# A change to a kernel

A Trainium2 kernel in raw Bass. Each change is traced through the code before it is run; then its result is given, and at the end why.

## The inputs

From the reference program:

~~~python
kernel_name = 'mk_dlrm_tower_d1_rec_r8_c0af91'
~~~

The reference program's inputs, by name, type and shape:

~~~text
dense_ctx: float32 [1024, 16]
ids: int32 [1024, 39]
tbl_0: float32 [1000, 16]
tbl_1: float32 [12500, 16]
tbl_2: float32 [1250, 16]
tbl_3: float32 [12500, 16]
tbl_4: float32 [12500, 16]
tbl_5: float32 [125000, 16]
tbl_6: float32 [1250, 16]
tbl_7: float32 [1000, 16]
tbl_8: float32 [1000, 16]
tbl_9: float32 [1250, 16]
tbl_10: float32 [12500, 16]
tbl_11: float32 [1000, 16]
tbl_12: float32 [125000, 16]
tbl_13: float32 [1000, 16]
tbl_14: float32 [12500, 16]
tbl_15: float32 [1000, 16]
tbl_16: float32 [12500, 16]
tbl_17: float32 [12500, 16]
tbl_18: float32 [12500, 16]
tbl_19: float32 [1000, 16]
tbl_20: float32 [125000, 16]
tbl_21: float32 [1250, 16]
tbl_22: float32 [12500, 16]
tbl_23: float32 [12500, 16]
tbl_24: float32 [125000, 16]
tbl_25: float32 [1250, 16]
tbl_26: float32 [12500, 16]
tbl_27: float32 [12500, 16]
tbl_28: float32 [125000, 16]
tbl_29: float32 [125000, 16]
tbl_30: float32 [12500, 16]
tbl_31: float32 [1000, 16]
tbl_32: float32 [1250, 16]
tbl_33: float32 [1250, 16]
tbl_34: float32 [12500, 16]
tbl_35: float32 [12500, 16]
tbl_36: float32 [12500, 16]
tbl_37: float32 [1250, 16]
tbl_38: float32 [12500, 16]
W_top1: float32 [272, 512]
b_top1: float32 [512]
W_top2: float32 [512, 256]
b_top2: float32 [256]
W_top3: float32 [256, 1]
L0_rec_W1: float32 [128, 39, 39]
L0_rec_b1: float32 [128]
L0_rec_W2: float32 [128, 128, 39]
L0_rec_b2: float32 [128]
~~~

## The kernel

This version passes the check below.

~~~python
from contextlib import ExitStack
import numpy as np
import concourse.bass as bass
from concourse import mybir
F32 = mybir.dt.float32
F32R = mybir.dt.float32r
BF16 = mybir.dt.bfloat16
I32 = mybir.dt.int32
ALU = mybir.AluOpType
ACT = mybir.ActivationFunctionType
AX = mybir.AxisListType
P = 128
B, M, D = 1024, 39, 16
S = 128
NCTX, N1, N2 = 16, 512, 256
DC = 4
CH = DC * P
TILES = B // P
CPT = D // DC
CHUNKS = TILES * CPT
PARTS = 3
KP = 3
NF = 7
NK = M // 2 + 1
ML, HL = 4, 32
NG = S // HL
NJ = 10
NSPREAD = 1 + NF + NJ
F_ROWS = [M * min(KP, NK - KP * t) for t in range(NF)]
J_ROWS = [HL * min(ML, M - ML * j) for j in range(NJ)]
WHOLE, BY_DVE, BY_POOL = "whole", "dve", "pool"
F_MODE = [[WHOLE] * NF] * CPT
J_MODE = [[WHOLE] * NJ] * CPT
SEQ = [("T", 0), ("J", 0), ("A", 0), ("F", 0), ("J", 1), ("F", 1), ("J", 2), ("F", 2),
       ("J", 3), ("F", 3), ("J", 4), ("F", 4), ("J", 5), ("F", 5), ("J", 6), ("F", 6),
       ("X1", 0), ("J", 7), ("J", 8), ("J", 9), ("X2", 0)]
NS = len(SEQ)
MLP_AT = {7: 1, 11: 2, 15: 3}
SPREAD_AHEAD = 4
SUB_LAG = 2
X_LAG = 2
ACC_LAG = 3
GATHER_SHARE = {3: range(0, 11), 0: range(11, 22), 1: range(22, 33), 2: range(33, 39)}
PARTS_AT = 14
Z_RING, H_RING = 4, 2
def spread_matrices():
    sel = np.zeros((PARTS * M, NSPREAD, P), np.float32)
    for part in range(PARTS):
        for k in range(KP):
            for h in range(M):
                sel[part * M + h, 0, k * M + h] = 1.0
                for t in range(NF):
                    if KP * t + k < NK:
                        sel[part * M + (h + KP * t + k) % M, 1 + t, k * M + h] = 1.0
        for j in range(NJ):
            for m in range(ML):
                if ML * j + m < M:
                    sel[part * M + ML * j + m, 1 + NF + j, m * HL:(m + 1) * HL] = 1.0
    return sel
def pair_weights(w1):
    w1 = np.asarray(w1)
    ahead = np.zeros((P, NF, S), w1.dtype)
    back = np.zeros((P, NF, S), w1.dtype)
    for t in range(NF):
        for k in range(KP * t, min(KP * t + KP, NK)):
            for h in range(M):
                p = (k - KP * t) * M + h
                ahead[p, t] = w1[:, h, (h + k) % M]
                if k:
                    back[p, t] = w1[:, (h + k) % M, h]
    return ahead, back
def cross_weights(w2):
    w2 = np.asarray(w2)
    out = np.zeros((ML, HL, NJ, NG, S), w2.dtype)
    for j in range(NJ):
        for m in range(ML):
            if ML * j + m < M:
                out[m, :, j] = w2[:, :, ML * j + m].T.reshape(NG, HL, S).transpose(1, 0, 2)
    return out.reshape(P, NJ, NG, S)
def build(nc, dram, tables, out):
    f_split = any(m != WHOLE for row in F_MODE for m in row)
    j_split = any(m != WHOLE for row in J_MODE for m in row)
    with ExitStack() as ctx:
        def sb(name, shape, dt=F32):
            return ctx.enter_context(nc.sbuf_tensor(name, shape, dt))
        def ps(name, shape, dt=F32):
            return ctx.enter_context(nc.psum_tensor(name, shape, dt))
        def sem(name):
            return ctx.enter_context(nc.semaphore(name))
        w2 = sb("w2", [P, NJ, NG, S])
        w2h = sb("w2h", [P, NJ, NG, S], F32R) if j_split else None
        w2l = sb("w2l", [P, NJ, NG, S], F32R) if j_split else None
        w1 = sb("w1", [P, NF, S])
        w1h = sb("w1h", [P, NF, S], F32R) if f_split else None
        w1l = sb("w1l", [P, NF, S], F32R) if f_split else None
        spread = sb("spread", [P, NSPREAD, P], BF16)
        wt1 = sb("wt1", [P, 3, N1])
        wt2 = sb("wt2", [P, N1 // P, N2])
        wt3 = sb("wt3", [P, N2 // P])
        bias1 = sb("bias1", [P, 1])
        bias2 = sb("bias2", [P, 1])
        biast1 = sb("biast1", [P, N1 // P])
        biast2 = sb("biast2", [P, N2 // P])
        ident = sb("ident", [P, P], BF16)
        ctx_t = sb("ctx_t", [P, P])
        idx = sb("idx", [P, M], I32)
        emb = sb("emb", [P, M * D])
        rest = sb("rest", [P, M * D])
        embp = sb("embp", [P, PARTS, M * D], BF16)
        e_t = sb("e_t", [P, 2, CH], BF16)
        a_sb = sb("a_sb", [P, 2, CH])
        zf = sb("zf", [P, Z_RING, CH])
        zfh = sb("zfh", [P, H_RING, CH], F32R) if f_split else None
        zfl = sb("zfl", [P, H_RING, CH], F32R) if f_split else None
        zj = sb("zj", [P, Z_RING, NG, CH])
        zjh = sb("zjh", [P, H_RING, NG, CH], F32R) if j_split else None
        zjl = sb("zjl", [P, H_RING, NG, CH], F32R) if j_split else None
        x1 = sb("x1", [P, 2, CH])
        x1r = sb("x1r", [P, 2, NG, CH])
        x2 = sb("x2", [P, 2, CH])
        acc1 = sb("acc1", [P, CH])
        acc2 = sb("acc2", [P, CH])
        p1 = sb("p1", [P, P])
        p2 = sb("p2", [P, P])
        h1 = sb("h1", [P, N1 // P, P])
        h2 = sb("h2", [P, N2 // P, P])
        y = sb("y", [P, 1])
        w1_back = zj[:, 0, :, :].rearrange("p g n -> p (g n)")[:, 0:NF * S]
        spread_f = zj[:, 1:3, :, :].rearrange("p r g n -> p (r g n)")[0:PARTS * M, 0:NSPREAD * P]
        ident_f = x1[:, 0, 0:P]
        bank_f = ps("bank_f", [P, 2, CH])
        bank_j = ps("bank_j", [P, 2, CH])
        l1_acc = ps("l1_acc", [P, CH])
        l2_acc = ps("l2_acc", [P, 2, CH])
        misc = ps("misc", [P, CH])
        misc_t = misc[:, :].bitcast(BF16)
        in_w2, in_w1, in_small = sem("in_w2"), sem("in_w1"), sem("in_small")
        in_spread, in_ident = sem("in_spread"), sem("in_ident")
        in_idx, in_ctx, in_emb = sem("in_idx"), sem("in_ctx"), sem("in_emb")
        gather_begun, out_done = sem("gather_begun"), sem("out_done")
        spread_ready, w1_summed = sem("spread_ready"), sem("w1_summed")
        w_rounded, w_ready = sem("w_rounded"), sem("w_ready")
        parts_step, parts_done = sem("parts_step"), sem("parts_done")
        transposed, et_ready = sem("transposed"), sem("et_ready")
        f_spread, j_spread, a_copied = sem("f_spread"), sem("j_spread"), sem("a_copied")
        f_made, j_made = sem("f_made"), sem("j_made")
        f_rounded, j_rounded = sem("f_rounded"), sem("j_rounded")
        f_sub = {BY_DVE: sem("f_sub_dve"), BY_POOL: sem("f_sub_pool")}
        j_sub = {BY_DVE: sem("j_sub_dve"), BY_POOL: sem("j_sub_pool")}
        f_used, j_used = sem("f_used"), sem("j_used")
        x1_done, x2_done, x1_spread = sem("x1_done"), sem("x2_done"), sem("x1_spread")
        acc1_done, acc2_done = sem("acc1_done"), sem("acc2_done")
        p1_done, p2_done = sem("p1_done"), sem("p2_done")
        mlp_mm, mlp_act = sem("mlp_mm"), sem("mlp_act")
        def upto(i, q, per_chunk, t=0):
            return i * (CPT * per_chunk) + (q * per_chunk + t)
        def split_upto(modes, kinds, i, q, t):
            n = len(modes[0])
            row = [m in kinds for r in modes for m in r]
            k = q * n + t
            while k < 0:
                i, k = i - 1, k + CPT * n
            while k > CPT * n:
                i, k = i + 1, k - CPT * n
            return i * sum(row) + sum(row[:k])
        def wait(eng, s, value):
            if isinstance(value, int) and value <= 0:
                return
            eng.wait_ge(s, value)
        class Work:
            def __init__(self, modes, made, rounded, sub, used, z, zh, zl):
                self.modes, self.n = modes, len(modes[0])
                self.made, self.rounded, self.sub, self.used = made, rounded, sub, used
                self.z, self.zh, self.zl = z, zh, zl
            def mode(self, q, t):
                k = (q * self.n + t) % (CPT * self.n)
                return self.modes[k // self.n][k % self.n]
            def slot(self, q, t, ring):
                return (q * self.n + t) % ring
            def z_free(self, eng, i, q, t):
                u = t - Z_RING
                mode = self.mode(q, u)
                if mode == WHOLE:
                    wait(eng, self.used, upto(i, q, self.n, u + 1))
                else:
                    wait(eng, self.rounded, split_upto(self.modes, (BY_DVE, BY_POOL), i, q, u + 1))
                    wait(eng, self.sub[mode], split_upto(self.modes, (mode,), i, q, u + 1))
            def part_free(self, eng, i, q, t):
                wait(eng, self.used, upto(i, q, self.n, t - H_RING + 1))
        F = Work(F_MODE, f_made, f_rounded, f_sub, f_used, zf, zfh, zfl)
        J = Work(J_MODE, j_made, j_rounded, j_sub, j_used, zj, zjh, zjl)
        def has(kind, c):
            if c is None:
                return True
            return 0 <= c < CHUNKS if kind in ("J", "X2") else 0 <= c + 1 < CHUNKS
        def item(i, q, c, k):
            dq = k // NS
            kind, t = SEQ[k % NS]
            if not has(kind, None if c is None else c + dq):
                return None
            q += dq
            return kind, t, i, q if kind in ("J", "X2") else q + 1
        LOOP_TILES = TILES - 2
        def run(eng, step):
            step(0, -1, -1)
            step(0, 0, 0)
            step(0, 1, 1)
            with eng.Fori(0, LOOP_TILES) as i:
                for q in range(2, CPT + 2):
                    step(i, q, None)
            for c in range(CPT * LOOP_TILES + 2, CHUNKS + 1):
                step(c // CPT, c % CPT, c)
        def norm(i, q):
            return i + q // CPT, q % CPT
        block = ctx.enter_context(nc.Block())
        @block.sync
        def _(sp):
            sp.dma_start(idx[:, :], dram["ids"][0:P, :]).then_inc(in_idx, 16)
            sp.dma_start(spread_f, dram["spread"]).then_inc(in_spread, 16)
            sp.dma_start(ident_f, dram["ident"]).then_inc(in_ident, 16)
            sp.dma_start(w1[:, :, :], dram["w1_ahead"]).then_inc(in_w1, 16)
            sp.dma_start(w1_back, dram["w1_back"].rearrange("p t s -> p (t s)")).then_inc(in_w1, 16)
            sp.dma_start(w2[:, :, :, :], dram["w2"]).then_inc(in_w2, 16)
            sp.dma_start(wt1[:, 0:2, :], dram["W_top1"][0:2 * S, :].rearrange("(k p) n -> p k n", p=P)
                         ).then_inc(in_small, 16)
            sp.dma_start(wt1[0:NCTX, 2, :], dram["W_top1"][2 * S:, :]).then_inc(in_small, 16)
            sp.dma_start(wt2[:, :, :], dram["W_top2"].rearrange("(k p) n -> p k n", p=P)).then_inc(in_small, 16)
            for dst, name in ((wt3, "W_top3"), (bias1, "b1"), (bias2, "b2"), (biast1, "b_top1"),
                              (biast2, "b_top2")):
                sp.dma_start(dst[:, :], dram[name]).then_inc(in_small, 16)
            def step(i, q, c):
                tile, cq = norm(i, q)
                if cq == CPT - 1 and (c is None or tile + 2 < TILES):
                    rows = bass.ds((tile + 2) * P, P)
                    wait(sp, in_emb, (tile + 2) * (16 * M))
                    sp.dma_start(idx[:, :], dram["ids"][rows, :]).then_inc(in_idx, 16)
                if cq == 0 and (c is None or c > 0):
                    store(tile - 1)
                for k in range(NS):
                    it = item(i, q, c, k - X_LAG)
                    if it and it[0] == "X1":
                        spread_x1(it[2], it[3])
            def spread_x1(i, q):
                s = q % 2
                wait(sp, x1_done, upto(i, q, 1, 1))
                for r in range(ML):
                    for g in range(NG):
                        sp.dma_start(x1r[HL * r:HL * (r + 1), s, g, :], x1[HL * g:HL * (g + 1), s, :]
                                     ).then_inc(x1_spread, 16)
            def store(tile):
                row = tile * P
                wait(sp, mlp_mm, tile * 3)
                sp.dma_start(ctx_t[0:NCTX, :], dram["ctx_t"][:, bass.ds(row, P)]).then_inc(in_ctx, 16)
                sp.wait_ge(mlp_act, tile * 3 + 3)
                sp.dma_start(out[bass.ds(row, P), :], y[:, :]).then_inc(out_done, 16)
            run(sp, step)
            sp.wait_ge(out_done, 16 * TILES)
        @block.gpsimd
        def _(pool):
            def gather(tile, fields):
                for f in fields:
                    if f == 0:
                        wait(pool, parts_done, tile)
                        pool.wait_ge(in_idx, (tile + 1) * 16)
                        pool.sem_inc(gather_begun, 1)
                    nc.gpsimd.indirect_dma_start(
                        out=emb[:, f * D:(f + 1) * D], out_offset=None, in_=tables[f],
                        in_offset=bass.IndirectOffsetOnAxis(ap=idx[:, f:f + 1], axis=0),
                    ).then_inc(in_emb, 16)
            def subtract(w, t, i, q):
                if w.mode(q, t) != BY_POOL:
                    return
                w.part_free(pool, i, q, t)
                pool.wait_ge(w.rounded, split_upto(w.modes, (BY_DVE, BY_POOL), i, q, t + 1))
                zs, hs = w.slot(q, t, Z_RING), w.slot(q, t, H_RING)
                nc.gpsimd.tensor_tensor(w.zl[:, hs], w.z[:, zs], w.zh[:, hs].bitcast(F32),
                                        ALU.subtract).then_inc(w.sub[BY_POOL], 1)
            def step(i, q, c):
                tile, cq = norm(i, q)
                tile += 2 if cq == CPT - 1 else 1
                fields = list(GATHER_SHARE[cq]) if c is None or tile < TILES else []
                for k in range(NS):
                    if fields and k % 2 == 0:
                        gather(tile, [fields.pop(0)])
                    it = item(i, q, c, k - SUB_LAG)
                    if it and it[0] in "FJ":
                        subtract(F if it[0] == "F" else J, it[1], it[2], it[3])
            gather(0, range(M))
            run(pool, step)
        @block.scalar
        def _(act):
            act.wait_ge(in_ident, 16)
            nc.scalar.copy(ident[:, :], ident_f).then_inc(spread_ready, 1)
            act.wait_ge(in_spread, 16)
            nc.scalar.copy(spread[0:PARTS * M, :, :].rearrange("p u n -> p (u n)"), spread_f
                           ).then_inc(spread_ready, 1)
            if f_split:
                act.wait_ge(w1_summed, 1)
                nc.scalar.copy(w1h[:, :, :], w1[:, :, :]).then_inc(w_rounded, 1)
            if j_split:
                act.wait_ge(in_w2, 16)
                nc.scalar.copy(w2h[:, :, :, :], w2[:, :, :, :]).then_inc(w_rounded, 1)
            act.wait_ge(in_small, 16 * 8)
            def copy_transposed(i, q):
                act.wait_ge(transposed, upto(i, q, 1, 1))
                wait(act, j_spread, upto(i, q - 1, NJ))
                nc.scalar.copy(e_t[0:PARTS * M, q % 2, :], misc_t[0:PARTS * M, 0:CH]).then_inc(et_ready, 1)
            def copy_a(i, q):
                act.wait_ge(f_spread, upto(i, q, 1 + NF, 1))
                wait(act, f_made, upto(i, q - 1, NF))
                nc.scalar.copy(a_sb[:, q % 2, :], bank_f[:, 0, :]).then_inc(a_copied, 1)
            def round_z(w, t, i, q):
                if w.mode(q, t) == WHOLE:
                    return
                w.part_free(act, i, q, t)
                act.wait_ge(w.made, upto(i, q, w.n, t + 1))
                nc.scalar.copy(w.zh[:, w.slot(q, t, H_RING)], w.z[:, w.slot(q, t, Z_RING)]
                               ).then_inc(w.rounded, 1)
            def end_layer1(i, q):
                act.wait_ge(f_used, upto(i, q, NF, NF))
                wait(act, x1_spread, upto(i, q - 1, 16 * ML * NG))
                wait(act, acc1_done, upto(i, q - 1, 1))
                wait(act, j_made, upto(i, q - 1, NJ))
                nc.scalar.activation(x1[:, q % 2, :], l1_acc[:, :], ACT.Relu, bias=bias1[:, 0:1]
                                     ).then_inc(x1_done, 1)
            def end_layer2(i, q):
                act.wait_ge(j_used, upto(i, q, NJ, NJ))
                wait(act, acc2_done, upto(i, q - 1, 1))
                nc.scalar.activation(x2[:, q % 2, :], l2_acc[:, q % 2, :], ACT.Relu, bias=bias2[:, 0:1]
                                     ).then_inc(x2_done, 1)
            def mlp(tile, layer):
                act.wait_ge(mlp_mm, tile * 3 + layer)
                if layer == 3:
                    wait(act, out_done, tile * 16)
                    nc.scalar.copy(y[:, :], misc[:, 0:1]).then_inc(mlp_act, 1)
                    return
                dst, bias, n = ((h1, biast1, N1), (h2, biast2, N2))[layer - 1]
                for k in range(n // P):
                    last = nc.scalar.activation(dst[:, k, :], misc[:, k * P:(k + 1) * P], ACT.Relu,
                                                bias=bias[:, k:k + 1])
                last.then_inc(mlp_act, 1)
            def step(i, q, c):
                tile, cq = norm(i, q)
                for k in range(NS):
                    it = item(i, q, c, k)
                    if it and it[0] == "T":
                        copy_transposed(it[2], it[3])
                    if it and it[0] == "A":
                        copy_a(it[2], it[3])
                    if it and it[0] in "FJ":
                        round_z(F if it[0] == "F" else J, it[1], it[2], it[3])
                    it = item(i, q, c, k - X_LAG)
                    if it and it[0] == "X1":
                        end_layer1(it[2], it[3])
                    if it and it[0] == "X2":
                        end_layer2(it[2], it[3])
                    if cq == 0 and (c is None or c > 0) and k in MLP_AT:
                        mlp(tile - 1, MLP_AT[k])
            run(act, step)
        @block.vector
        def _(dve):
            dve.wait_ge(in_w1, 32)
            nc.vector.tensor_tensor(w1[:, :, :].rearrange("p t s -> p (t s)"),
                                    w1[:, :, :].rearrange("p t s -> p (t s)"), w1_back,
                                    ALU.add).then_inc(w1_summed, 1)
            if f_split:
                dve.wait_ge(w1_summed, 1)
                dve.wait_ge(w_rounded, 1)
                nc.vector.tensor_tensor(w1l[:, :, :], w1[:, :, :], w1h[:, :, :].bitcast(F32),
                                        ALU.subtract).then_inc(w_ready, 1)
            if j_split:
                dve.wait_ge(w_rounded, 1 + f_split)
                nc.vector.tensor_tensor(w2l[:, :, :, :], w2[:, :, :, :], w2h[:, :, :, :].bitcast(F32),
                                        ALU.subtract).then_inc(w_ready, 1)
            dve.wait_ge(w1_summed, 1)
            dve.wait_ge(spread_ready, 2)
            def make_parts(tile):
                dve.wait_ge(in_emb, (tile + 1) * (16 * M))
                wait(dve, transposed, tile * CPT)
                nc.vector.tensor_copy(embp[:, 0, :], emb[:, :]).then_inc(parts_step, 1)
                dve.wait_ge(parts_step, tile * 3 + 1)
                nc.vector.tensor_tensor(rest[:, :], emb[:, :], embp[:, 0, :], ALU.subtract
                                        ).then_inc(parts_step, 1)
                dve.wait_ge(parts_step, tile * 3 + 2)
                nc.vector.tensor_copy(embp[:, 1, :], rest[:, :]).then_inc(parts_step, 1)
                dve.wait_ge(parts_step, tile * 3 + 3)
                nc.vector.tensor_tensor(embp[:, 2, :], rest[:, :], embp[:, 1, :], ALU.subtract
                                        ).then_inc(parts_done, 1)
            def make_f(t, i, q):
                dve.wait_ge(f_spread, upto(i, q, 1 + NF, t + 2))
                if t == 0:
                    dve.wait_ge(a_copied, upto(i, q, 1, 1))
                F.z_free(dve, i, q, t)
                nc.vector.tensor_tensor(zf[:, F.slot(q, t, Z_RING), :], a_sb[:, q % 2, :],
                                        bank_f[:, (t + 1) % 2, :], ALU.mult).then_inc(f_made, 1)
            def make_j(t, i, q):
                dve.wait_ge(j_spread, upto(i, q, NJ, t + 1))
                if t == 0:
                    dve.wait_ge(x1_spread, upto(i, q, 16 * ML * NG, 16 * ML * NG))
                J.z_free(dve, i, q, t)
                e_row = bank_j[:, t % 2:t % 2 + 1, :].broadcast_to([P, NG, CH])
                nc.vector.tensor_tensor(zj[:, J.slot(q, t, Z_RING)], x1r[:, q % 2], e_row,
                                        ALU.mult).then_inc(j_made, 1)
            def subtract(w, t, i, q):
                if w.mode(q, t) != BY_DVE:
                    return
                w.part_free(dve, i, q, t)
                dve.wait_ge(w.rounded, split_upto(w.modes, (BY_DVE, BY_POOL), i, q, t + 1))
                zs, hs = w.slot(q, t, Z_RING), w.slot(q, t, H_RING)
                nc.vector.tensor_tensor(w.zl[:, hs], w.z[:, zs], w.zh[:, hs].bitcast(F32),
                                        ALU.subtract).then_inc(w.sub[BY_DVE], 1)
            def sum_d(i, q, x, x_done, acc, acc_done, p, p_done):
                tile, cq = norm(i, q)
                dve.wait_ge(x_done, upto(i, q, 1, 1))
                if cq == 0:
                    wait(dve, p_done, tile)
                    nc.vector.tensor_copy(acc[:, :], x[:, q % 2, :]).then_inc(acc_done, 1)
                    return
                dve.wait_ge(acc_done, upto(i, q, 1))
                nc.vector.tensor_tensor(acc[:, :], acc[:, :], x[:, q % 2, :], ALU.add).then_inc(acc_done, 1)
                if cq == CPT - 1:
                    dve.wait_ge(acc_done, upto(i, q, 1, 1))
                    wait(dve, mlp_mm, tile * 3)
                    nc.vector.tensor_reduce(p[:, :], acc[:, :].rearrange("p (d b) -> p b d", d=DC),
                                            AX.X, ALU.add).then_inc(p_done, 1)
            def step(i, q, c):
                tile, cq = norm(i, q)
                if c == -1:
                    make_parts(0)
                for k in range(NS):
                    it = item(i, q, c, k)
                    if it and it[0] == "F":
                        make_f(it[1], it[2], it[3])
                    if it and it[0] == "J":
                        make_j(it[1], it[2], it[3])
                    it = item(i, q, c, k - SUB_LAG)
                    if it and it[0] in "FJ":
                        subtract(F if it[0] == "F" else J, it[1], it[2], it[3])
                    it = item(i, q, c, k - ACC_LAG)
                    if it and it[0] == "X1":
                        sum_d(it[2], it[3], x1, x1_done, acc1, acc1_done, p1, p1_done)
                    if it and it[0] == "X2":
                        sum_d(it[2], it[3], x2, x2_done, acc2, acc2_done, p2, p2_done)
                    if k == PARTS_AT and cq == 2 and (c is None or tile + 1 < TILES):
                        make_parts(tile + 1)
            run(dve, step)
        @block.tensor
        def _(pe):
            pe.wait_ge(spread_ready, 2)
            pe.wait_ge(w1_summed, 1)
            pe.wait_ge(in_w2, 16)
            wait(pe, w_ready, f_split + j_split)
            pe.wait_ge(in_small, 16 * 8)
            emb_by_d = embp[:, :, :].rearrange("p a (f d) -> p d (a f)", d=D)
            def transpose_chunk(i, q):
                tile, cq = norm(i, q)
                pe.wait_ge(parts_done, tile + 1)
                wait(pe, et_ready, upto(i, q, 1))
                wait(pe, mlp_act, (tile - (1 if cq < 2 else 0)) * 3)
                for d in range(DC):
                    last = nc.tensor.transpose(misc_t[0:PARTS * M, d * P:(d + 1) * P],
                                               emb_by_d[:, cq * DC + d, :], ident[:, :])
                last.then_inc(transposed, 1)
            def spread_f_rows(u, i, q):
                if u == 0:
                    pe.wait_ge(et_ready, upto(i, q, 1, 1))
                if u == 2:
                    pe.wait_ge(a_copied, upto(i, q, 1, 1))
                else:
                    wait(pe, f_made, upto(i, q, NF, u - 2 if u > 2 else u - 1))
                nc.tensor.matmul(bank_f[:, u % 2, :], spread[0:PARTS * M, u, :],
                                 e_t[0:PARTS * M, q % 2, :], start=True, stop=True).then_inc(f_spread, 1)
            def spread_j_rows(t, i, q):
                wait(pe, j_made, upto(i, q, NJ, t - 1))
                nc.tensor.matmul(bank_j[:, t % 2, :], spread[0:PARTS * M, 1 + NF + t, :],
                                 e_t[0:PARTS * M, q % 2, :], start=True, stop=True).then_inc(j_spread, 1)
            def contract(w, t, i, q, acc, rows, tiles):
                mode = w.mode(q, t)
                if mode == WHOLE:
                    pe.wait_ge(w.made, upto(i, q, w.n, t + 1))
                    passes = [(0, 3)]
                else:
                    pe.wait_ge(w.rounded, split_upto(w.modes, (BY_DVE, BY_POOL), i, q, t + 1))
                    passes = [(1, 4), (2, 4), (1, 5)]
                for k, (a, b) in enumerate(passes):
                    if b == 5:
                        pe.wait_ge(w.sub[mode], split_upto(w.modes, (mode,), i, q, t + 1))
                    for g, ops in enumerate(tiles):
                        last = nc.tensor.matmul(acc, ops[a][0:rows], ops[b][0:rows],
                                                start=(t == 0 and k == 0 and g == 0),
                                                stop=(t == w.n - 1 and k == len(passes) - 1
                                                      and g == len(tiles) - 1))
                last.then_inc(w.used, 1)
            def contract_f(t, i, q):
                if t == 0:
                    wait(pe, x1_done, upto(i, q, 1))
                zs, hs = F.slot(q, t, Z_RING), F.slot(q, t, H_RING)
                split = F.mode(q, t) != WHOLE
                contract(F, t, i, q, l1_acc[:, :], F_ROWS[t],
                         [(w1[:, t, :], split and w1h[:, t, :], split and w1l[:, t, :],
                           zf[:, zs, :], split and zfh[:, hs, :], split and zfl[:, hs, :])])
            def contract_j(t, i, q):
                if t == 0:
                    wait(pe, x2_done, upto(i, q - 1, 1))
                zs, hs = J.slot(q, t, Z_RING), J.slot(q, t, H_RING)
                split = J.mode(q, t) != WHOLE
                contract(J, t, i, q, l2_acc[:, q % 2, :], J_ROWS[t],
                         [(w2[:, t, g, :], split and w2h[:, t, g, :], split and w2l[:, t, g, :],
                           zj[:, zs, g, :], split and zjh[:, hs, g, :], split and zjl[:, hs, g, :])
                          for g in range(NG)])
            def mlp(tile, layer):
                if layer == 1:
                    pe.wait_ge(p1_done, tile + 1)
                    pe.wait_ge(p2_done, tile + 1)
                    pe.wait_ge(in_ctx, (tile + 1) * 16)
                    if isinstance(tile, int) and tile == TILES - 1:
                        pe.wait_ge(et_ready, CHUNKS)
                    else:
                        pe.wait_ge(et_ready, upto(tile + 1, 1, 1, 1))
                    src = [(p1[:, :], wt1[:, 0, :]), (p2[:, :], wt1[:, 1, :]),
                           (ctx_t[0:NCTX, :], wt1[0:NCTX, 2, :])]
                    n = N1
                elif layer == 2:
                    pe.wait_ge(mlp_act, tile * 3 + 1)
                    src = [(h1[:, k, :], wt2[:, k, :]) for k in range(N1 // P)]
                    n = N2
                else:
                    pe.wait_ge(mlp_act, tile * 3 + 2)
                    for k in range(N2 // P):
                        last = nc.tensor.matmul(misc[:, 0:1], h2[:, k, :], wt3[:, k:k + 1],
                                                start=(k == 0), stop=(k == N2 // P - 1))
                    last.then_inc(mlp_mm, 1)
                    return
                for o in range(n // P):
                    for k, (x, w) in enumerate(src):
                        last = nc.tensor.matmul(misc[:, o * P:(o + 1) * P], w[:, o * P:(o + 1) * P], x,
                                                start=(k == 0), stop=(k == len(src) - 1))
                last.then_inc(mlp_mm, 1)
            def spread_item(it):
                if it is None:
                    return
                if it[0] == "T":
                    transpose_chunk(it[2], it[3])
                if it[0] == "A":
                    spread_f_rows(0, it[2], it[3])
                if it[0] == "F":
                    spread_f_rows(it[1] + 1, it[2], it[3])
                if it[0] == "J":
                    spread_j_rows(it[1], it[2], it[3])
            def step(i, q, c):
                tile, cq = norm(i, q)
                if c == -1:
                    for k in range(SPREAD_AHEAD):
                        spread_item(item(i, q, c, k))
                for k in range(NS):
                    it = item(i, q, c, k)
                    spread_item(item(i, q, c, k + SPREAD_AHEAD))
                    if it and it[0] == "F":
                        contract_f(it[1], it[2], it[3])
                    if it and it[0] == "J":
                        contract_j(it[1], it[2], it[3])
                    if cq == 0 and (c is None or c > 0) and k in MLP_AT:
                        mlp(tile - 1, MLP_AT[k])
            run(pe, step)
def kernel(**inputs):
    from concourse import bacc
    from concourse.bass_utils import run_bass_kernel_spmd
    nc = bacc.Bacc("TRN2", target_bir_lowering=False, num_devices=1)
    arrays = {}
    def load(name, a):
        a = np.ascontiguousarray(a)
        arrays[name] = a
        return nc.dram_tensor(name, a.shape, mybir.dt.from_np(a.dtype), kind="ExternalInput").ap()
    def columns(a):
        return np.asarray(a).reshape(-1, P).T
    ahead, back = pair_weights(inputs["L0_rec_W1"])
    dram = {
        "ids": load("ids", inputs["ids"]),
        "spread": load("spread_const", spread_matrices().reshape(PARTS * M, NSPREAD * P)),
        "ident": load("ident_const", np.eye(P, dtype=np.float32)),
        "w1_ahead": load("w1_ahead", ahead),
        "w1_back": load("w1_back", back),
        "w2": load("w2_pairs", cross_weights(inputs["L0_rec_W2"])),
        "ctx_t": load("ctx_transposed", np.asarray(inputs["dense_ctx"]).T),
        "W_top1": load("w_top1", inputs["W_top1"]),
        "W_top2": load("w_top2", inputs["W_top2"]),
        "W_top3": load("w_top3", columns(inputs["W_top3"])),
        "b1": load("cin_b1", columns(inputs["L0_rec_b1"])),
        "b2": load("cin_b2", columns(inputs["L0_rec_b2"])),
        "b_top1": load("mlp_b1", columns(inputs["b_top1"])),
        "b_top2": load("mlp_b2", columns(inputs["b_top2"])),
    }
    tables = [load(f"tbl_{f}", inputs[f"tbl_{f}"]) for f in range(M)]
    out = nc.dram_tensor("y_out", (B, 1), F32, kind="ExternalOutput").ap()
    build(nc, dram, tables, out)
    result = run_bass_kernel_spmd(nc, [arrays], core_ids=[0])
    return result.results[0]["y_out"]
~~~

## The check

Each version is built for the chip and then run in the instruction-level simulator with its race detector on. The run must end, and the outputs must be finite and agree with the reference within bounds. A version can fail by a data race, a semaphore race, a deadlock, NaN or inf, wrong values, a read of memory that it has not written, or a refusal by the build. The simulator fills memory that was never written with NaN and refuses most reads of bytes that still belong to an earlier tile.

## Change 1, to the kernel above

~~~diff
--- before.py
+++ after.py
@@ -151,9 +151,11 @@
         x1_done, x2_done, x1_spread = sem("x1_done"), sem("x2_done"), sem("x1_spread")
         acc1_done, acc2_done = sem("acc1_done"), sem("acc2_done")
         p1_done, p2_done = sem("p1_done"), sem("p2_done")
-        mlp_mm, mlp_act = sem("mlp_mm"), sem("mlp_act")
+        mlp_mm, mlp_act, y_free = sem("mlp_mm"), sem("mlp_act"), sem("y_free")
         def upto(i, q, per_chunk, t=0):
             return i * (CPT * per_chunk) + (q * per_chunk + t)
+        def mlp_upto(tile, layer):
+            return (tile + 1) * 3 + layer
         def split_upto(modes, kinds, i, q, t):
             n = len(modes[0])
             row = [m in kinds for r in modes for m in r]
@@ -215,6 +217,9 @@
         block = ctx.enter_context(nc.Block())
         @block.sync
         def _(sp):
+            sp.sem_inc(mlp_mm, 3)
+            sp.sem_inc(mlp_act, 3)
+            sp.sem_inc(y_free, 1)
             sp.dma_start(idx[:, :], dram["ids"][0:P, :]).then_inc(in_idx, 16)
             sp.dma_start(spread_f, dram["spread"]).then_inc(in_spread, 16)
             sp.dma_start(ident_f, dram["ident"]).then_inc(in_ident, 16)
@@ -249,10 +254,12 @@
                                      ).then_inc(x1_spread, 16)
             def store(tile):
                 row = tile * P
-                wait(sp, mlp_mm, tile * 3)
+                sp.wait_ge(mlp_mm, mlp_upto(tile, 0))
                 sp.dma_start(ctx_t[0:NCTX, :], dram["ctx_t"][:, bass.ds(row, P)]).then_inc(in_ctx, 16)
-                sp.wait_ge(mlp_act, tile * 3 + 3)
+                sp.wait_ge(mlp_act, mlp_upto(tile, 3))
                 sp.dma_start(out[bass.ds(row, P), :], y[:, :]).then_inc(out_done, 16)
+                sp.wait_ge(out_done, (tile + 1) * 16)
+                sp.sem_inc(y_free, 1)
             run(sp, step)
             sp.wait_ge(out_done, 16 * TILES)
         @block.gpsimd
@@ -329,9 +336,9 @@
                 nc.scalar.activation(x2[:, q % 2, :], l2_acc[:, q % 2, :], ACT.Relu, bias=bias2[:, 0:1]
                                      ).then_inc(x2_done, 1)
             def mlp(tile, layer):
-                act.wait_ge(mlp_mm, tile * 3 + layer)
+                act.wait_ge(mlp_mm, mlp_upto(tile, layer))
                 if layer == 3:
-                    wait(act, out_done, tile * 16)
+                    act.wait_ge(y_free, tile + 1)
                     nc.scalar.copy(y[:, :], misc[:, 0:1]).then_inc(mlp_act, 1)
                     return
                 dst, bias, n = ((h1, biast1, N1), (h2, biast2, N2))[layer - 1]
@@ -420,7 +427,7 @@
                 nc.vector.tensor_tensor(acc[:, :], acc[:, :], x[:, q % 2, :], ALU.add).then_inc(acc_done, 1)
                 if cq == CPT - 1:
                     dve.wait_ge(acc_done, upto(i, q, 1, 1))
-                    wait(dve, mlp_mm, tile * 3)
+                    dve.wait_ge(mlp_mm, mlp_upto(tile, 0))
                     nc.vector.tensor_reduce(p[:, :], acc[:, :].rearrange("p (d b) -> p b d", d=DC),
                                             AX.X, ALU.add).then_inc(p_done, 1)
             def step(i, q, c):
@@ -452,11 +459,12 @@
             wait(pe, w_ready, f_split + j_split)
             pe.wait_ge(in_small, 16 * 8)
             emb_by_d = embp[:, :, :].rearrange("p a (f d) -> p d (a f)", d=D)
-            def transpose_chunk(i, q):
+            def transpose_chunk(i, q, c):
                 tile, cq = norm(i, q)
                 pe.wait_ge(parts_done, tile + 1)
                 wait(pe, et_ready, upto(i, q, 1))
-                wait(pe, mlp_act, (tile - (1 if cq < 2 else 0)) * 3)
+                if c is None or c > 0:
+                    pe.wait_ge(mlp_act, mlp_upto(tile - (1 if cq < 2 else 0), 0))
                 for d in range(DC):
                     last = nc.tensor.transpose(misc_t[0:PARTS * M, d * P:(d + 1) * P],
                                                emb_by_d[:, cq * DC + d, :], ident[:, :])
@@ -521,11 +529,11 @@
                            (ctx_t[0:NCTX, :], wt1[0:NCTX, 2, :])]
                     n = N1
                 elif layer == 2:
-                    pe.wait_ge(mlp_act, tile * 3 + 1)
+                    pe.wait_ge(mlp_act, mlp_upto(tile, 1))
                     src = [(h1[:, k, :], wt2[:, k, :]) for k in range(N1 // P)]
                     n = N2
                 else:
-                    pe.wait_ge(mlp_act, tile * 3 + 2)
+                    pe.wait_ge(mlp_act, mlp_upto(tile, 2))
                     for k in range(N2 // P):
                         last = nc.tensor.matmul(misc[:, 0:1], h2[:, k, :], wt3[:, k:k + 1],
                                                 start=(k == 0), stop=(k == N2 // P - 1))
@@ -536,11 +544,11 @@
                         last = nc.tensor.matmul(misc[:, o * P:(o + 1) * P], w[:, o * P:(o + 1) * P], x,
                                                 start=(k == 0), stop=(k == len(src) - 1))
                 last.then_inc(mlp_mm, 1)
-            def spread_item(it):
+            def spread_item(it, c):
                 if it is None:
                     return
                 if it[0] == "T":
-                    transpose_chunk(it[2], it[3])
+                    transpose_chunk(it[2], it[3], c)
                 if it[0] == "A":
                     spread_f_rows(0, it[2], it[3])
                 if it[0] == "F":
@@ -551,10 +559,10 @@
                 tile, cq = norm(i, q)
                 if c == -1:
                     for k in range(SPREAD_AHEAD):
-                        spread_item(item(i, q, c, k))
+                        spread_item(item(i, q, c, k), c)
                 for k in range(NS):
                     it = item(i, q, c, k)
-                    spread_item(item(i, q, c, k + SPREAD_AHEAD))
+                    spread_item(item(i, q, c, k + SPREAD_AHEAD), c)
                     if it and it[0] == "F":
                         contract_f(it[1], it[2], it[3])
                     if it and it[0] == "J":
~~~

### Trace

1. The diff, hunk by hunk.
- Semaphores: adds `y_free`, and `mlp_upto(tile, layer) = (tile + 1) * 3 + layer`.
- sync head: `sem_inc(mlp_mm, 3)`, `sem_inc(mlp_act, 3)`, `sem_inc(y_free, 1)` ahead of the first DMA.
- `store`: thresholds move to `mlp_upto`; a wait on `out_done` and an increment of `y_free` are added. Buffers `ctx_t` and `y`.
- scalar `mlp`: threshold on `mlp_mm`; the wait on `out_done` is replaced by `y_free >= tile + 1`.
- vector `sum_d`: threshold on `mlp_mm` before `p1`/`p2` are written.
- tensor `transpose_chunk`: takes `c`; the wait on `mlp_act` is skipped for c of -1 and 0. Bank `misc`.
- tensor `mlp` layers 2 and 3: thresholds on `mlp_act`.
- `spread_item` and its two callers pass `c`.

2. Are all waits on the two shifted semaphores converted? Old value is `tile * 3 + layer`, new is that plus 3, and SP adds 3 once. `mlp_mm` is waited on in `store`, scalar `mlp` and `sum_d`; `mlp_act` in `store`, `transpose_chunk`, and tensor layers 2 and 3. Each appears in the diff. Tensor layer 1 waits on `p1_done`, `p2_done`, `in_ctx` and `et_ready`, none of them shifted. Every threshold names the same producer as before.

3. Can SP's `sem_inc(mlp_mm, 3)` run concurrently with a PE increment of `mlp_mm`? PE's first increment ends `mlp(0, 1)`. That requires `pe.wait_ge(p1_done, 1)`, whose producer in `sum_d` comes after `dve.wait_ge(mlp_mm, mlp_upto(0, 0))`, that is 3. It also requires `in_ctx >= 16`, from a DMA that SP issues after its `sem_inc` instructions. Before PE has incremented, only SP's 3 can satisfy the DVE wait. Ordered.

4. The same question for `mlp_act`. ACT first increments it in `mlp(0, 1)` after `mlp_mm >= 4`. The value 4 needs PE's increment, which follows the `in_ctx` DMA, issued by SP after `sem_inc(mlp_act, 3)`. So SP's 3 precedes any increment by ACT. A value of 3 cannot be assembled from three ACT increments while SP's is outstanding. No mixture arises.

5. `transpose_chunk` by hand, looking for a threshold of zero or a lost wait.
- Step c=-1: `item(..., 0)` gives T of chunk 0. At k=17, k+4=21 gives T of chunk 1. Both carry c=-1 and skip; formerly their values were -3 and were skipped too.
- Step c=0, k=17: chunk 2, tile 0, cq 2. Skipped; formerly the value was 0.
- Step c=1, k=17: chunk 3, cq 3. Waits `mlp_upto(0, 0)` = 3, met by SP.
- Loop i=0, q=2: T carries q=4, so tile 1, cq 0; it waits `mlp_upto(0, 0)` = 3. q=3 does the same for chunk 5.
- q=4: chunk 6, tile 1, cq 2, waits 6, which is SP's 3 plus tile 0's three. PE's MLP layers sit at k=7, 11, 15 of that step, before k=17.
- A middle trip, i=3, q=4: chunk 18, tile 4, cq 2, waits 15 = 3 + 12, four tiles finished.
- Unrolled c=26 to 30 give chunks 28 to 31 and (from c=30) nothing beyond `has`. Chunk 31, tile 7, cq 3, waits 24 = 3 + 21.
The smallest emitted threshold is 3, and the protection of `misc` is unchanged.

6. Is `misc` shared safely between transposes and MLP? `mlp(0, 1)` runs in step c=4 and waits `et_ready >= upto(1, 1, 1, 1)` = 6, so chunk 5 has been copied out. Chunk 6 follows `mlp_act >= 6`, after ACT has read layer 3. Neither link has moved.

7. Does `y_free` replace the removed wait on `out_done` fully? Tile 0: ACT needs 1, given by SP at the head; `y` has no earlier reader. Tile 1: ACT needs 2. SP reaches 2 only after `sp.wait_ge(out_done, (tile + 1) * 16)` with 16, meaning store 0 has read `y` completely; the Trainium skill, in "DMA: Bandwidth & Descriptors", says only the full 16 shows that all data landed. Tile 7 needs 8 = 1 + 7. Only SP increments `y_free`, in its own program order, and a sequencer increment after a passed wait carries the DMA's completion, with no engine instruction in flight between them. The write-after-read on `y` is closed.

8. Could the new blocking wait in SP close a cycle? SP already waited for `mlp_act` of the same tile before the store; the addition waits only for the DMA just issued. `store(0)` opens step c=4. ACT reaches layer 3 at k=15 of that step. SP's next duty, `spread_x1` for chunk 5, is at k=18 and needs ACT's `end_layer1`, also at k=18. J rows of chunk 4 need `x1_spread` of chunk 4, sent in step c=3. Nothing on the path to `mlp_act` = 6 needs SP after `store` begins, except `in_ctx`, issued first. ACT's tile 1 wait is four chunks later. No cycle.

9. Also `ids` DMA: its place is at cq 3, away from the store. At the end, step c=32 calls `store(7)`: `mlp_mm >= 24`, `mlp_act >= 27`, `out_done >= 128`; the final wait is again 128. Totals: `mlp_act` reaches 3 + 24 = 27. These agree.

10. `ctx_t` and `p1`/`p2` overwrite: `store(1)` waits `mlp_mm >= 6`, all PE layers of tile 0 finished; DVE at tile 1 waits 6 likewise. `h1`: ACT layer 1 of tile 1 waits 7, after layer 2 of tile 0 at 5. All hold.

11. Builder side: loop expressions are of the same form as `(tile + 1) * 16` and `upto`; `sem_inc` is already used on Pool, here with a count of 3. About 41 semaphores stand against the 256 on the core, of which some are reserved; the Trainium skill gives the 256 in "Trainium Architecture — The Big Picture". `c` reaches both `spread_item` callers.

12. Weighing: no fault was found. The riskiest point is the two-engine increments of `mlp_mm` and `mlp_act`, closed by `dve.wait_ge(mlp_mm, mlp_upto(tile, 0))` and `pe.wait_ge(in_ctx, (tile + 1) * 16)`; the riskiest access is ACT's write of `y`, closed by `sp.wait_ge(out_done, (tile + 1) * 16)` before `sem_inc(y_free, 1)`. The remaining doubt is how the detector treats plain sequencer increments. The forecast is a pass.

Verdict before the run: it passes the check (chance of passing: 88 in 100).

### Result

The version passed the check.

## Why change 1 passed

A near version read memory that it had not written, or went out of bounds:

~~~text
RuntimeError: Attempt to read data for sbuf tensor y (id: 35) accessed memory that's uninitialized
~~~

From that version to this one:

~~~diff
--- before.py
+++ after.py
@@ -257,6 +257,8 @@
                 sp.wait_ge(mlp_mm, mlp_upto(tile, 0))
                 sp.dma_start(ctx_t[0:NCTX, :], dram["ctx_t"][:, bass.ds(row, P)]).then_inc(in_ctx, 16)
-                sp.wait_ge(mlp_act, tile * 3 + 3)
+                sp.wait_ge(mlp_act, mlp_upto(tile, 3))
                 sp.dma_start(out[bass.ds(row, P), :], y[:, :]).then_inc(out_done, 16)
+                sp.wait_ge(out_done, (tile + 1) * 16)
+                sp.sem_inc(y_free, 1)
             run(sp, step)
             sp.wait_ge(out_done, 16 * TILES)
~~~

The place most easily broken is the store of `y`. SP now runs `sp.sem_inc(mlp_act, 3)` at its head, so every threshold on `mlp_act` must move up by 3. For tile 0 the store waits `sp.wait_ge(mlp_act, mlp_upto(tile, 3))`, that is 6: SP's 3 plus ACT's three increments, the last from `nc.scalar.copy(y[:, :], misc[:, 0:1])`.

The near version kept `sp.wait_ge(mlp_act, tile * 3 + 3)`. For tile 0 that is 3, which SP's own head increment already meets. SP could then issue the store as soon as the `ctx_t` DMA was issued, before ACT wrote `y`. The message names exactly this: a read of `y` that is uninitialized. The rule follows from the code's counts; the message confirms the buffer.

The near version also had no `sp.sem_inc(y_free, 1)` in `store`, so `y_free` would have stayed at 1 and ACT's `act.wait_ge(y_free, tile + 1)`, which needs 2 for tile 1, would never have passed (not reached, since the read fails first). Here SP waits for `(tile + 1) * 16` on `out_done` before that increment. The Trainium skill, in "DMA: Bandwidth & Descriptors", says only the full count shows the transfer finished, so `y` is not overwritten while it is being read.

The trace in hindsight. The forecast was right. Step 2 decided it by checking that every wait on the shifted semaphores was converted, the store's among them; step 7 closed the reuse of `y`, and step 9 reached the final value of 27 = 3 + 24. Steps 3 and 4 showed that SP's increments precede those of PE and ACT.



The doubt left in step 12, how the detector treats plain sequencer increments, is settled for this program in the simulator: no race was reported. The pass settles nothing about the chip. No step rested on a left-out line.

To carry over. When a semaphore is given a head start, recompute every wait on it, and ask of each first-tile threshold whether the head start alone meets it. When a second semaphore replaces a wait on a DMA, check that its increment follows the full completion count.
